# A change to a kernel

A Trainium2 kernel in raw Bass. Each change is traced through the code before it is run; then its result is given, and at the end why.

## The inputs

From the reference program:

~~~python
kernel_name = 'mk_xattn_ffn_d4_seqx_r8_3784f4'
~~~

The reference program's inputs, by name, type and shape:

~~~text
x: float32 [8, 256, 128]
ctx_1024: float32 [8, 512, 128]
fside_BxS2_0: float32 [8, 512]
mask_Bx1xSxS2_ik0: int32 [8, 1, 256, 512]
mask_BxS2_bf1: bool [8, 512]
L0_ffn_router_w: float32 [16, 128]
L0_ffn_router_b: float32 [16]
L0_ffn_w1: float32 [512, 128]
L0_ffn_b1: float32 [512]
L0_ffn_w2: float32 [128, 512]
L0_ffn_b2: float32 [128]
L1_xattn_Wv: float32 [128, 128]
L1_xattn_Wk: float32 [128, 128]
L1_xattn_Wq: float32 [128, 128]
L1_xattn_Wo: float32 [128, 128]
L1_xattn_bo: float32 [128]
L1_ffn_norm1_w: float32 [128]
L1_ffn_w1: float32 [512, 128]
L1_ffn_act_scale: float32 [1]
L1_ffn_act_bias: float32 [1]
L1_ffn_norm2_w: float32 [512]
L1_ffn_w2: float32 [128, 512]
L2_xattn_Wq: float32 [1024, 128]
L2_xattn_Wkv: float32 [2048, 128]
L2_xattn_Wout: float32 [128, 1024]
L2_xattn_b_out: float32 [128]
L2_ffn_wqkv: float32 [2, 128, 1536]
L2_ffn_q_scale: float32 [2, 64]
L2_ffn_k_scale: float32 [2, 64]
L2_ffn_wo: float32 [2, 512, 128]
L2_ffn_ln_g: float32 [2, 128]
L2_ffn_ln_b: float32 [2, 128]
L2_ffn_w1: float32 [2, 128, 682]
L2_ffn_b1: float32 [2, 682]
L2_ffn_w2: float32 [2, 341, 128]
L2_ffn_b2: float32 [2, 128]
L3_xattn_wq: float32 [128, 128]
L3_xattn_bq: float32 [128]
L3_xattn_wk: float32 [128, 128]
L3_xattn_bk: float32 [128]
L3_xattn_wv: float32 [128, 128]
L3_xattn_bv: float32 [128]
L3_xattn_wo: float32 [128, 128]
L3_xattn_bo: float32 [128]
L3_ffn_clip_x: float32 [1]
L3_ffn_clip_down: float32 [1]
L3_ffn_w_gate: float32 [352, 128]
L3_ffn_w_up: float32 [352, 128]
L3_ffn_w_down: float32 [128, 352]
~~~

## The kernel

This version passes the check below. Parts that the changes do not touch are left out, as marked.

~~~python
import numpy as np
import concourse.bass as bass
from concourse import mybir
from contextlib import ExitStack
F32 = mybir.dt.float32
BF16 = mybir.dt.bfloat16
I32 = mybir.dt.int32
U8 = mybir.dt.uint8
ACT = mybir.ActivationFunctionType
ALU = mybir.AluOpType
AX = mybir.AxisListType
P = 128
B = 8
D = 128
S = 256
KV = 512
TPB = S // P
CPB = KV // P
NT = B * TPB
PAIRS = B // 2
AHEAD = 2
HEADS = 16
LN_EPS = 1e-5
MAGIC = 12582912.0
class Signal:
    def __init__(self, nc, ctx, name):
        self.sem = ctx.enter_context(nc.semaphore(name))
        self.before = 0
    def after(self, n):
        return self.sem, n + self.before
class Ring:
# ... lines 32 to 54 left out
    def close(self, tail=0):
        total, size = self.lead + self.per * B + tail, len(self.banks)
        for n in range(size):
            for s in (self.filled[n], self.drained[n]):
                s.before += (total + size - 1 - n) // size
class Machine:
    def __init__(self, nc, ctx, dram):
        self.nc, self.dram = nc, dram
        self.signals = []
        def sig(name):
            self.signals.append(Signal(nc, ctx, name))
            return self.signals[-1]
# ... lines 67 to 74 left out
        self.normed = sig("normed")
# ... lines 76 to 116 left out
        self.zeroed = sig("zeroed")
        self.h_moved = sig("h_moved")
        self.s_filled = [sig("s_filled_even"), sig("s_filled_odd")]
        self.s_drained = [sig("s_drained_even"), sig("s_drained_odd")]
        self.st_filled = sig("st_filled")
# ... lines 122 to 128 stand in the diff
        self.first_keys_ones = sig("first_keys_ones")
        self.first_keys_filled = sig("first_keys_filled")
        self.first_keys_copied = sig("first_keys_copied")
        self.first_keys_step = sig("first_keys_step")
        self.first_keys_split = sig("first_keys_split")
# ... lines 134 to 145 stand in the diff
        self.bias_split = sig("bias_split")
        self.max_split = sig("max_split")
# ... lines 148 to 150 left out
        self.stack_landed = [sig(f"stack{n}_landed") for n in range(3)]
# ... lines 152 to 163 left out
CONSTS = [("minus_half", 64), ("ident", P), ("spread4", 4 * P), ("spread2", 8 * P),
          ("ones", P), ("band", 3 * P), ("shift", P), ("last", P),
# ... lines 166 to 168 left out
def load_constants(m, ctx):
# ... lines 170 to 197 left out
    for s in m.signals:
        s.before += {m.loaded: 32, m.tables_loaded: 0}.get(s, 2)
# ... lines 200 to 205 left out
class Norm:
# ... lines 207 to 229 left out
    def scale(self, dve, b, u, src):
        m = self.m
        for w, js in enumerate(self.halves):
            dve.wait_ge(*m.row_rstd.after(2 * b + w + 1))
            for j in js:
                dve.tensor_scalar(self.xn[u][:, j, :], src(j), self.mv[:, j, 0:1], self.rs[:, j:j + 1],
                                  ALU.subtract, ALU.mult).then_inc(m.normed.sem, 1)
# ... lines 237 to 242 left out
    def close(self, steps):
        m, t = self.m, self.tiles
        for s, n in ((m.row_stats, t), (m.row_moments, t), (m.var_eps, 2), (m.row_rstd, 2), (m.normed, t)):
            s.before += n * steps
def l0_cross_attention(m):
    nc, d, x, k = m.nc, m.dram, m.x, m.consts
    with ExitStack() as ctx:
        sb = lambda name, shape, dt=F32: sbuf(m, ctx, f"{name}_l0x", shape, dt)
# ... lines 251 to 260 left out
        first = lambda f: (0, 0, f - ring.lead)
# ... lines 262 to 264 left out
        with nc.Block() as block:
# ... lines 266 to 276 left out
            def _(pool):
                pool.memset(xnT[:, B * S:], 0.0).then_inc(m.zeroed.sem, 1)
# ... lines 279 to 305 left out
            def _(act):
# ... lines 307 to 311 left out
                act.wait_ge(*m.zeroed.after(1))
# ... lines 313 to 356 left out
        for s, n in ((m.streamed[0], 32 * (PAIRS + 1)), (m.streamed[1], 32 * PAIRS), (m.zeroed, 1), (m.h_moved, B + 2),
                     (m.scores_ready, NT + TPB), (m.max_ready, NT + TPB), (m.probs_ready, NT + TPB), (m.turned, NT),
                     (m.turned_copied, NT), (m.sums_inverted, B), (m.pv_done, B), (m.pv_copied, B)):
            s.before += n
def turn_all(m, pe, act, ring, first, src, dst, at0=0):
    for f in range(NT // 4):
        at = first(at0 + f)
        if pe is not None:
            pe.wait_ge(*m.normed.after(4 * f + 4))
# ... lines 366 to 372 left out
def l0_block_ffn(m):
# ... lines 374 to 380 left out
    with ExitStack() as ctx:
        sb = lambda name, shape, dt=F32: sbuf(m, ctx, f"{name}_l0f", shape, dt)
# ... lines 383 to 398 left out
        first = lambda f: (0, 0, f - ring.lead)
# ... lines 400 to 402 left out
        with nc.Block() as block:
# ... lines 404 to 415 left out
            def _(pool):
                pool.memset(chosenT[:], 0.0).then_inc(m.zeroed.sem, 1)
# ... lines 418 to 420 left out
            def _(dve):
# ... lines 422 to 426 left out
                dve.tensor_tensor(logits[:, :, 0:NB], ring.bank(*at[1:])[:, 0:NT * NB].rearrange("p (t n) -> p t n", n=NB),
                                  router_b[:].unsqueeze(1).to_broadcast([P, NT, NB]), ALU.add)\
# ... lines 429 to 457 left out
            def _(act):
# ... lines 459 to 466 left out
                act.wait_ge(*m.zeroed.after(1))
# ... lines 468 to 526 left out
        for s, n in ((m.loaded, 16 * (5 + HC)), (m.step, 2 * NT + 2), (m.zeroed, 1), (m.mask_ready, 1), (m.pv_done, STEPS), (m.pv_copied, STEPS),
                     (m.turned, STEPS), (m.x_updated, STEPS)):
            s.before += n
def head_attention(m, tag, hd, wq, wk, wv, wo, bo, bq=None, bk=None, bv=None, mask=None, key_mask=None, key_bias=None):
    nc, d, x, k = m.nc, m.dram, m.x, m.consts
    small = hd == D // HEADS
    G = 4 if small else 2
    NG = HEADS // G
    W = P // G
    NK = 1 if small else NG
    VW = HEADS * W
    VF = 1 if small else CPB * VW // 512
    UNITS = HEADS * TPB
# ... lines 540 to 542 left out
    masked = key_bias is None
# ... lines 544 to 548 left out
    K = Q + (0 if small else HEADS * S // 512)
# ... lines 550 to 552 left out
    after = {LAST: 2, SUMS: 3, OUT: 13} if small else {LAST: 1, SUMS: 2, OUT: 9}
# ... lines 554 to 561 left out
    assert max(after[f] for f in range(Q, V)) < UNITS - DEEP and max(after[f] for f in range(GROUP)) < UNITS - 1
    with ExitStack() as ctx:
        norm = Norm(m, ctx, NT, tag, buffers=1)
        sb = lambda name, shape, dt=F32: sbuf(m, ctx, f"{name}_{tag}", shape, dt)
# ... lines 566 to 571 left out
        q = [sb(f"q{u}", [P, HEADS, S], BF16 if small else F32) for u in range(2)]
        v = [sb(f"v{u}", [P, CPB, VW]) for u in range(2)]
        nmax = sb("nmax", [P, 2, UNITS])
        sums = sb("sums", [P, 2, TPB, HEADS])
        inv = sb("inv", [P, TPB * HEADS])
        inv_rest, nothing = sb("inv_rest", [P, TPB * HEADS]), sb("nothing", [P, TPB * HEADS])
        inv_parts = sb("inv_parts", [P, TPB, 3, HEADS], BF16)
# ... lines 579 to 584 left out
        if small:
            PAIR = HEADS // 2
            kT = [sb(f"kT{u}", [P, PAIR, KV], BF16) for u in range(2)]
# ... lines 588 to 593 left out
            first_zeros += [kT[0][:], zero[:], q[0][:]]
            later_zeros += [kT[1][:], q[1][:]]
            zeros += [q_all[:, B * S:]]
            STACK = [(0, 0, 0), (8, 0, 1), (16, 1, 0), (24, 1, 1), (48, 0, 2), (56, 2, 0)]
            NSTACK = 4 * len(STACK)
        else:
            wqk = sb("wqk", [P, HEADS, D])
# ... lines 601 to 626 left out
        if not small:
            folds = s_ps + t_ps
            QUART = HEADS // 4
# ... lines 630 to 637 left out
        first = lambda f: (0, 0, f - ring.lead)
# ... lines 639 to 644 left out
        with nc.Block() as block:
            @block.sync
            def _(sp):
# ... lines 648 to 657 left out
                def stream_bias(b, u):
                    sp.dma_start(bias_b[u][:], key_bias[0, bass.ds(b * KV, KV)].partition_broadcast(P)).then_inc(m.bias_moved[u].sem, 16)
                for u in range(2):
                    stream(u, u)
                    if key_bias is not None:
                        stream_bias(u, u)
                loads = [(wv_s[:], wv), (bo_s[:], bo)]
                if not small:
                    loads.append((wo_s[:], wo.rearrange("(g p) n -> p g n", p=P)))
                if key_mask is not None:
                    loads.append((key_u8[:, 0:B * KV], key_mask[0].partition_broadcast(P)))
                for dst, src in loads:
                    sp.dma_start(dst, src).then_inc(m.loaded.sem, 16)
                n = len(loads)
                if small:
                    sp.wait_ge(*m.zeroed.after(NPADDED))
# ... lines 674 to 683 left out
                def stack(i, u):
                    b = 2 * i + u + 1
                    sp.wait_ge(*m.parts_split.after(2 * b + 1))
                    for w in range(2):
                        for row, _, of_k in STACK:
                            sp.dma_start(kT[1 - u][64 * w + row:64 * w + row + hd, :, :], parts[64 * w:64 * w + 64, of_k, 0:KV])\
                                .then_inc(m.stacked[1 - u].sem, 16)
                    if isinstance(i, int):
                        sp.wait_ge(*m.zeroed.after(NFIRST))
                    sp.wait_ge(*m.parts_split.after(2 * b + 2))
                    for w in range(2):
                        for row, of_q, _ in STACK:
                            sp.dma_start(q[1 - u][64 * w + row:64 * w + row + hd, w:HEADS:2, :],
                                         parts[64 * w:64 * w + 64, of_q, KV:KV + S]).then_inc(m.stacked[1 - u].sem, 16)
                if small:
                    sp.wait_ge(*m.zeroed.after(NK0))
                    stack(-1, 1)
                    sp.wait_ge(*m.zeroed.after(NFIRST + NLATER))
                with sp.Fori(0, PAIRS) as i:
                    for u in range(2):
# ... lines 704 to 710 left out
                        if key_bias is not None:
                            sp.wait_ge(*m.max_ready.after(UNITS * (2 * i + u + 1)))
                            stream_bias(2 * i + u + AHEAD, u)
                for u in range(2):
                    sp.wait_ge(*m.streamed[u].after(per_load * (PAIRS + 1)))
                    if key_bias is not None:
# ... lines 717 to 720 left out
            def _(pool):
                for t in padded + first_zeros[:1]:
                    pool.memset(t, 0.0).then_inc(m.zeroed.sem, 1)
# ... lines 724 to 738 left out
                def split_inv(b):
                    part = lambda r: inv_parts[:, :, r, :]
                    heads = lambda t: t[:].rearrange("p (t h) -> p t h", h=HEADS)
# ... lines 742 to 749 left out
                if small:
                    pool.memset(first_zeros[1], 0.0).then_inc(m.zeroed.sem, 1)
                    pool.wait_ge(*m.zeroed.after(NK0))
                    pool.wait_ge(*ring.empty(*prepared(K)))
                    split(-1, 1, 0)
                    pool.memset(first_zeros[2], 0.0).then_inc(m.zeroed.sem, 1)
                    pool.wait_ge(*m.zeroed.after(NFIRST))
# ... lines 757 to 759 left out
                for t in later_zeros:
                    pool.memset(t, 0.0).then_inc(m.zeroed.sem, 1)
                pool.wait_ge(*m.zeroed.after(NFIRST + NLATER))
# ... lines 763 to 774 left out
            def _(dve):
# ... lines 776 to 824 left out
                def convert_mask(i, u):
# ... lines 826 to 829 left out
                    else:
                        of = key_u8[:, bass.ds(b * KV, KV)].unsqueeze(1)
# ... lines 832 to 875 left out
            def _(act):
                def drain(i, u, f, at, unused=False):
# ... lines 878 to 885 left out
                    if f == SUMS:
                        act.wait_ge(*ring.full(*at))
                        act.activation(invT[0:3 * HEADS, :], ring.bank(*at[1:])[0:3 * HEADS, 0:S], ACT.Copy).then_inc(ring.drains(*at[1:]), 1)
# ... lines 889 to 953 left out
            def _(pe):
                def fold_bias():
                    pe.wait_ge(*m.loaded.after(16 * NLOAD))
                    pe.matmul(t_ps[0][0:1, 0:D], k["ones"][0:1, 0:1], bo_s[:], start=True, stop=False)
# ... lines 958 to 975 left out
                def fill(i, u, f, at, unused=False):
# ... lines 977 to 982 left out
                    if f == SUMS:
                        pe.wait_ge(*m.inv_split.after(b + 1))
                        pe.wait_ge(*ring.free(*at))
                        for j in range(TPB):
                            ins = pe.matmul(bank[0:3 * HEADS, j * P:(j + 1) * P], inv_parts[:, j].rearrange("p r h -> p (r h)"), k["ident_bf"],
# ... lines 988 to 996 left out
                    elif f == OUT:
                        pe.wait_ge(*ring.free(*at))
                        pe.wait_ge(*ring.empty(at[0], at[1], at[2] + (order.index(OUT - 1) - order.index(OUT) if i is not PAIRS else -1)))
                        for j in range(TPB):
                            out = bank[:, j * D:(j + 1) * D]
                            pe.matmul(out, k["ones"][0:1, :], bo_s[:], start=True, stop=False)
# ... lines 1003 to 1024 left out
                def scores(i, u, n):
# ... lines 1026 to 1029 left out
                    pe.matmul(out, q[u][:, h, j * P:(j + 1) * P], kT[u][:, h // 2, :] if small else ctxT[u][:], start=True, stop=True)\
# ... lines 1031 to 1040 left out
                for f in range(TURNS):
                    at = first(T0 + f)
                    pe.wait_ge(*m.normed.after(4 * f + 4))
# ... lines 1044 to 1066 left out
                pe.wait_ge(*m.zeroed.after(NFIRST + NLATER))
# ... lines 1068 to 1100 left out
        for s, n in ((m.loaded, 16 * NLOAD), (m.step, NSTEP), (m.ready_made, 1), (m.qk_loaded, 16 * NQK),
                     (m.zeroed, NFIRST + NLATER), (m.streamed[0], per_load * (PAIRS + 1)),
# ... lines 1103 to 1110 left out
            s.before += n
# ... lines 1112 to 1119 left out
class FirstKeys:
    STACK = [(0, 0, 0), (8, 0, 1), (16, 1, 0), (24, 1, 1), (32, 0, 2), (40, 2, 0)]
    def __init__(self, m, tag):
        self.held = ExitStack()
        sb = lambda name, shape, dt=F32: sbuf(m, self.held, f"{name}_{tag}_first", shape, dt)
        self.m = m
        self.wk, self.bk, self.ctxT = sb("wk", [P, P]), sb("bk", [P, 1]), sb("ctxT", [P, 2 * KV])
        self.k_all, self.rest, self.zero = sb("k_all", [P, 2, KV]), sb("rest", [P, KV + S]), sb("zero", [P, KV])
        self.parts = sb("parts", [P, 3, KV + S], BF16)
# ... lines 1129 to 1138 stand in the diff
        m, HD = self.m, D // HEADS
        sp.dma_start(self.wk[:], self.w).then_inc(m.first_keys_loaded.sem, 16)
        sp.dma_start(self.ctxT[:], m.dram["ctxT"][:, 0:2 * KV]).then_inc(m.first_keys_loaded.sem, 16)
        if self.b is not None:
            sp.dma_start(self.bk[:], self.b.rearrange("o (p n) -> (o p) n", n=1)).then_inc(m.first_keys_loaded.sem, 16)
        if self.key_bias is not None:
            sp.dma_start(self.kb[:], self.key_bias).then_inc(m.first_bias_loaded.sem, 16)
# ... lines 1146 to 1152 stand in the diff
                    sp.dma_start(self.kT[b][64 * w + row:64 * w + row + HD, :, :], self.parts[64 * w:64 * w + 64, of_k, 0:KV])\
                        .then_inc(m.first_keys_landed.sem, 16)
            if self.key_bias is not None:
                if b == 0:
                    sp.wait_ge(*m.first_bias_moved.after(16))
                for w in range(2):
                    sp.dma_start(self.kT[b][64 * w + 48:64 * w + 51, :, :],
                                 self.kb_rows[3 * b:3 * b + 3, :].unsqueeze(1).to_broadcast([3, HEADS // 2, KV]))\
                        .then_inc(m.first_keys_landed.sem, 16)
    def tensor(self, pe, banks):
        m = self.m
        pe.wait_ge(*m.first_keys_loaded.after(self.loads))
        for b in range(2):
            pe.matmul(banks[b], self.wk[:], self.ctxT[:, b * KV:(b + 1) * KV], start=True, stop=True).then_inc(m.first_keys_filled.sem, 1)
    def scalar(self, act, banks):
        m = self.m
        if self.b is not None:
            act.wait_ge(*m.first_keys_loaded.after(self.loads))
# ... lines 1171 to 1174 left out
            else:
                act.activation(self.k_all[:, b, :], banks[b], ACT.Identity, bias=self.bk[:, 0:1]).then_inc(m.first_keys_copied.sem, 1)
# ... lines 1177 to 1184 stand in the diff
            pool.wait_ge(*m.first_bias_loaded.after(16))
            split_parts(pool, m.first_keys_step, 0, self.kb[:], lambda r: self.kb_parts[:, r, :], self.kb_rest[:], self.zero[0:B, :],
                        m.first_bias_split)
            at = 3
        for b in range(2):
            pool.wait_ge(*m.first_keys_copied.after(b + 1))
            if b:
                pool.wait_ge(*self.landed[0])
            split_parts(pool, m.first_keys_step, at + 3 * b, self.k_all[:, b, :], lambda r: self.parts[:, r, 0:KV], self.rest[:, 0:KV],
# ... lines 1194 to 1200 stand in the diff
def pair_attention(m, tag, wq, wk, wv, wo, bo, bq=None, bk=None, bv=None, mask=None, mask_t=None, key_bias=None):
    nc, d, x, k = m.nc, m.dram, m.x, m.consts
    HD, PP = D // HEADS, HEADS // 2
    T = B * PP
    LEAD = 7
    NST, NV = 3, 2
    biased, masked = key_bias is not None, mask is not None
    MASKED = -1e20
    first = m.first_keys
    STACK = first.STACK
    R1 = 48 + (3 if biased else 0)
    R2 = R1 + 3
    STACKED = 16 * (4 * len(STACK) + (2 if biased else 0))
# ... lines 1214 to 1229 left out
    with ExitStack() as ctx:
        sb = lambda name, shape, dt=F32: sbuf(m, ctx, f"{name}_{tag}", shape, dt)
# ... lines 1232 to 1239 left out
        kT = first.kT + [sb("kT2", [P, PP, KV], BF16)]
        q = [sb(f"q{u}", [P, PP, S], BF16) for u in range(NST)]
        bo_all = sb("bo_all", [P, D])
        v = [sb(f"v{u}", [P, CPB, HEADS * 32]) for u in range(NV)]
# ... lines 1244 to 1250 left out
        inv = sb("inv", [P, TPB, HEADS])
# ... lines 1252 to 1259 left out
        if biased:
# ... lines 1261 to 1269 left out
        CTX_PARTS = [range(2, 3), range(3, 5), range(5, B)]
        ctx_landed = lambda b: [m.ctx_landed[n].after(16) for n, part in enumerate(CTX_PARTS) if b in part][0]
# ... lines 1272 to 1278 stand in the diff
        def split_q(eng, step, at):
            split(eng, step, at, q_all[:], lambda r: parts[:, r, KV:], rest[:, KV:], zero[:, 0:S], m.q_split)
        with nc.Block() as block:
            @block.sync
            def _(sp):
# ... lines 1284 to 1291 left out
                    sp.dma_start(maskT_i[b % 2][:], mask_t[b * KV:(b + 1) * KV, :].rearrange("(c p) t -> p c t", p=P))\
                        .then_inc(m.mask_t_landed[b % 2].sem, 16)
# ... lines 1294 to 1302 stand in the diff
                            .then_inc(m.stack_landed[b % NST].sem, 16)
                    if biased:
                        sp.dma_start(kT[b % NST][64 * w + 48:64 * w + 51, :, :],
                                     kb_rows[3 * b:3 * b + 3, :].unsqueeze(1).to_broadcast([3, PP, KV]))\
                            .then_inc(m.stack_landed[b % NST].sem, 16)
# ... lines 1308 to 1318 stand in the diff
                    for w in range(2):
                        sp.dma_start(q[b % NST][64 * w + R1:64 * w + R2, 4 * half:4 * half + 4, :], mT[n % 2][12 * w:12 * w + 12, :])\
# ... lines 1321 to 1326 left out
                for dst, src in ((wo_s, wo), (bo_s, bo)):
                    sp.dma_start(dst[:], src).then_inc(m.loaded.sem, 16)
# ... lines 1329 to 1336 stand in the diff
                load_ctx(0)
# ... lines 1338 to 1348 stand in the diff
                    if masked:
                        sp.wait_ge(*m.mask_ready.after(b - 1))
# ... lines 1351 to 1367 left out
            def _(pool):
# ... lines 1369 to 1373 left out
                def convert_mask(b):
                    pool.wait_ge(*landed(m.mask_landed, b, 16))
                    if b >= 2:
                        for n in range(2):
                            pool.wait_ge(*m.s_drained[n].after(2 * PP * (b - 1)))
                    pool.tensor_scalar(mask_b[b % 2][:], mask_i[b % 2][:], 0.0, MASKED, ALU.is_equal, ALU.mult).then_inc(m.mask_ready.sem, 1)
                def convert_mask_t(b):
                    pool.wait_ge(*landed(m.mask_t_landed, b, 16))
                    if b >= 2:
                        pool.wait_ge(*m.st_filled.after(2 * PP * (b - 1)))
                    pool.tensor_scalar(maskT_b[b % 2][:], maskT_i[b % 2][:], 0.0, MASKED, ALU.is_equal, ALU.mult)\
                        .then_inc(m.mask_t_ready.sem, 1)
                def split_keys(b):
                    pool.wait_ge(*is_drained(K, b, 0))
                    pool.wait_ge(*stack_landed(b - 1))
                    if b == 2:
                        pool.wait_ge(*first.landed[1])
                    split_k(pool, m.pool_step, 6 * (b - 2) + 3)
                def split_queries(b):
                    pool.wait_ge(*is_drained(Q, b, 0))
                    if b == 1:
                        pool.wait_ge(*stack_landed(0))
                    split_q(pool, m.pool_step, 6 * (b - 1))
                def add_bias(b):
                    pool.wait_ge(*m.normed.after(TPB * (b + 1)))
                    if b == 0:
                        pool.wait_ge(*m.bo_spread.after(1))
                    rows = x[:, TPB * b:TPB * (b + 1), :]
                    pool.tensor_tensor(rows, rows, bo_all[:].unsqueeze(1).to_broadcast([P, TPB, D]), ALU.add).then_inc(m.bias_added.sem, 1)
# ... lines 1403 to 1411 left out
                power(0, 1, 1)
                power(1, 2, 2)
# ... lines 1414 to 1421 stand in the diff
                for u in range(NV):
                    pool.memset(v[u][:].rearrange("p c (h w) -> p (c h) w", w=32)[:, :, HD:HD + 1], 1.0).then_inc(m.zeroed.sem, 1)
                power(2, B, 3)
# ... lines 1425 to 1433 stand in the diff
                        order.append((8 * b - 18, split_keys, (b,)))
                        order.append((8 * b - 15.1, split_queries, (b,)))
# ... lines 1436 to 1442 left out
            def _(dve):
# ... lines 1444 to 1451 left out
                def scale(b):
# ... lines 1453 to 1455 left out
                    for j in range(TPB):
                        dve.tensor_scalar(xn[b % 2][:, j, :], x[:, TPB * b + j, :], mv[:, b, j, 0:1], rs[:, b, j:j + 1],
                                          ALU.subtract, ALU.mult).then_inc(m.normed.sem, 1)
                def maximum(t, j, w):
                    b, p = divmod(t, PP)
# ... lines 1461 to 1472 left out
                def normalise(b, j):
# ... lines 1474 to 1477 left out
                    dve.tensor_tensor(on[:, j, :].rearrange("p (h e) -> p h e", e=HD), heads[:, :, 0:HD],
                                      inv[:, j, :].unsqueeze(2).to_broadcast([P, HEADS, HD]), ALU.mult).then_inc(m.misc_drained.sem, 1)
                def add_output(b):
                    dve.wait_ge(*is_filled(OUT, b, 0))
                    dve.wait_ge(*m.bias_added.after(b + 1))
# ... lines 1483 to 1490 stand in the diff
                if bq is not None:
                    dve.tensor_scalar(bq_s[:], bq_s[:], SC, None, ALU.mult).then_inc(m.ready_made.sem, 1)
# ... lines 1493 to 1495 left out
                if bv is not None:
                    dve.wait_ge(*m.loaded.after(NLOAD))
                    dve.tensor_scalar(bv_all[:], k["ones"], bv_s[:, 0:1], None, ALU.mult).then_inc(m.ready_made.sem, 1)
# ... lines 1499 to 1513 left out
            def _(act):
# ... lines 1515 to 1526 left out
                def drain(job, b, half):
# ... lines 1528 to 1546 left out
                    if job == V:
                        if b >= NV:
                            act.wait_ge(*m.pv_done.after(4 * (b - NV + 1)))
                        else:
                            act.wait_ge(*m.zeroed.after(2 * NV))
                        act.activation(v[b % NV][:].rearrange("p c (h w) -> p (c h) w", w=32)[:, :, 0:HD],
                                       misc[:].rearrange("p (n e) -> p n e", e=HD), ACT.Copy).then_inc(drained, 1)
                    if job == MX:
                        n = 2 * b + half
                        if n >= 2:
                            act.wait_ge(*landed(m.max_moved, n - 2, 32))
                        act.activation(mT[n % 2][:], misc[0:24, 0:S], ACT.Copy).then_inc(drained, 1)
                    if job == ONT:
                        act.activation(onT[:], misc[:, 0:S], ACT.Copy).then_inc(drained, 1)
# ... lines 1561 to 1568 stand in the diff
                act.activation(bo_all[:], misc[:, 0:D], ACT.Copy).then_inc(m.bo_spread.sem, 1)
                for t in range(-LEAD, LAST_SLOT + 1):
                    for j in range(2):
                        before = t - 1 + j
                        if 0 <= before < T:
                            exponential(before, 1 - j)
# ... lines 1575 to 1580 left out
            def _(pe):
                def fill(job, b, half):
# ... lines 1583 to 1585 left out
                    if (job, b) == (XT, 1):
                        pe.wait_ge(*m.bo_spread.after(1))
                    if job == XT:
                        pe.wait_ge(*m.normed.after(TPB * (b + 1)))
# ... lines 1590 to 1619 left out
                def transposed_scores(t, j):
                    b, p = divmod(t, PP)
# ... lines 1622 to 1629 left out
                    if j == 0 and p % 4 == 0:
                        pe.wait_ge(*landed(m.max_moved, 2 * b + p // 4, 32))
                    for e in range(2):
                        c = 2 * j + e
                        for w in range(2):
                            rows = slice(64 * w, 64 * w + R2)
                            ins = pe.matmul(st_ps[j][:, w, e * S:(e + 1) * S], kT[b % NST][rows, p, c * P:(c + 1) * P], q[b % NST][rows, p, :],
                                            start=not masked, stop=not masked or e == 1)
                    ins.then_inc(m.st_filled.sem, 1)
                def scores(t, j):
                    b, p = divmod(t, PP)
                    if p == 0 and j == 0:
                        pe.wait_ge(*stack_landed(b))
                        if b < 2:
                            pe.wait_ge(*first.landed[b])
                    for w in range(2):
                        if 2 * t + j >= 1:
                            pe.wait_ge(*m.s_drained[w].after(2 * t + j))
                        rows = slice(64 * w, 64 * w + R1)
                        pe.matmul(s_ps[w][:], q[b % NST][rows, p, j * P:(j + 1) * P], kT[b % NST][rows, p, :], start=True, stop=True)\
                            .then_inc(m.s_filled[w].sem, 1)
                def outputs(group, c):
# ... lines 1652 to 1658 left out
                    for hh in range(4):
                        ins = pe.matmul(pv_ps[32 * hh:32 * hh + 32, 0:S], v[b % NV][:, c, (4 * g + hh) * 32:(4 * g + hh + 1) * 32],
# ... lines 1661 to 1667 left out
                if bv is None:
                    pe.matmul(misc[:, 0:D], k["ones"][0:1, :], bo_s[:], start=True, stop=True).then_inc(m.bo_turned.sem, 1)
                else:
                    pe.wait_ge(*m.ready_made.after(2))
                    pe.matmul(misc[:, 0:D], k["ones"][0:1, :], bo_s[:], start=True, stop=False)
                    pe.matmul(misc[:, 0:D], bv_all[:], wo_s[:], start=False, stop=True).then_inc(m.bo_turned.sem, 1)
                for t in range(-LEAD, LAST_SLOT + 1):
                    for j in range(2):
# ... lines 1676 to 1679 left out
                        if t >= 2 and (t - 2) // 2 < T // 2:
                            outputs((t - 2) // 2, 2 * (t % 2) + j)
# ... lines 1682 to 1689 stand in the diff
                     (m.s_filled[0], 2 * T), (m.s_filled[1], 2 * T), (m.s_drained[0], 2 * T), (m.s_drained[1], 2 * T),
                     (m.st_filled, 2 * T), (m.exp_done, 2 * T), (m.pv_done, T // 2), (m.pv_copied, T // 2),
                     (m.misc_filled, len(jobs)), (m.misc_drained, len(jobs)),
                     (m.sums_inverted, NT), (m.ready_made, 2 if bq is not None else 0)):
            s.before += n
# ... lines 1695 to 1701 stand in the diff
    first.held.close()
def l1_cross_attention(m):
# ... lines 1704 to 1710 left out
def l3_cross_attention(m):
    d = m.dram
    pair_attention(m, "l3x", d["L3_xattn_wq"], d["L3_xattn_wk"], d["L3_xattn_wv"], d["L3_xattn_wo"], d["L3_xattn_bo"],
                   bq=d["L3_xattn_bq"], bk=d["L3_xattn_bk"], bv=d["L3_xattn_bv"], key_bias=d["time_bias"])
def l1_bit_ffn(m):
# ... lines 1716 to 1721 left out
    with ExitStack() as ctx:
        sb = lambda name, shape, dt=F32: sbuf(m, ctx, f"{name}_l1f", shape, dt)
# ... lines 1724 to 1750 left out
        with nc.Block() as block:
# ... lines 1752 to 1772 left out
            def _(dve):
# ... lines 1774 to 1789 left out
                def quantise(s, n, at, tiles, rows, src, weight, r, dst, summed, width):
                    dve.tensor_tensor(r[:, rows, :], src[:, rows, :], weight[:].unsqueeze(1).to_broadcast([P, tiles, width]), ALU.mult)\
# ... lines 1792 to 1816 left out
                dve.wait_ge(*m.normed.after(NT))
# ... lines 1818 to 1835 left out
            def _(act):
                for j in range(NT):
                    act.wait_ge(*m.normed.after(j + 1))
# ... lines 1839 to 1870 left out
            def _(pe):
                pe.wait_ge(*m.ready_made.after(1))
                pe.matmul(w_ps[:], k["ones"], wsum[:], start=True, stop=True).then_inc(m.max_spread.sem, 1)
# ... lines 1874 to 1908 left out
        for s, n in ((m.loaded, 96), (m.ready_made, 2), (m.max_spread, 1), (m.step, SETUP + 6 + NT + ROW_STEPS * STEPS),
# ... lines 1910 to 1913 left out
            s.before += n
# ... lines 1915 to 1930 left out
def local_attention(m, layer):
    nc, d, x, k = m.nc, m.dram, m.x, m.consts
    NH, HD = 8, 64
    INNER = NH * HD
    NG = NH // 2
# ... lines 1936 to 1947 left out
    after = {QK: 1, QK + 1: 1, QK + 2: 2, QK + 3: 2, LAST: 1, SUMS: 2, TURN: 1, TURN + 1: 3, TURN + 2: 3, TURN + 3: 4, SPREAD: 5,
             SPREAD + 1: 5, V: 4, V + 1: 6, OUT: 6}
# ... lines 1950 to 1956 left out
    with ExitStack() as ctx:
        sb = lambda name, shape, dt=F32: sbuf(m, ctx, f"{name}_l2a{layer}", shape, dt)
# ... lines 1959 to 1971 left out
        kT = [sb(f"kT{u}", [P, NG, S]) for u in range(2)]
# ... lines 1973 to 1976 left out
        inv_parts = sb("inv_parts", [P, TPB, 3, HEADS], BF16)
# ... lines 1978 to 1986 left out
        first = lambda f: (0, 0, f - ring.lead)
# ... lines 1988 to 1993 left out
        def other_half(eng, j, w):
            for hf in range(2):
                to, of = slice(32 * hf, 32 * hf + 32), slice(32 - 32 * hf, 64 - 32 * hf)
                eng.tensor_tensor(other[:, j, w, :, to], qk[:, j, w, :, of], tb[:, w, j, to].unsqueeze(1).to_broadcast([P, NH, 32]),
                                  ALU.mult).then_inc(m.rotated.sem, 1)
        with nc.Block() as block:
# ... lines 2000 to 2008 left out
            def _(pool):
                zeros = [hT[:, B * S:], o[1][:], nothing[:], inv_parts[:], invT[:]] + [t[:] for t in q]
                for t in zeros:
                    pool.memset(t, 0.0).then_inc(m.zeroed.sem, 1)
                pool.memset(sums[:, 1], 1.0).then_inc(m.zeroed.sem, 1)
                pool.wait_ge(*m.ready_made.after(6))
                pool.sem_inc(m.passed.sem, 1)
                pool.wait_ge(*m.zeroed.after(8))
# ... lines 2017 to 2053 left out
            def _(dve):
                shift_tokens(m, None, dve, None, ring, first, hb)
                dve.wait_ge(*m.loaded.after(64))
                for w, (a, bb) in enumerate((("rot_qa", "rot_qb"), ("rot_ka", "rot_kb"))):
                    sc = lambda lo, n: scales[:, w, lo:lo + n].unsqueeze(1).to_broadcast([P, TPB, n])
# ... lines 2059 to 2066 left out
                dve.wait_ge(*m.zeroed.after(8))
# ... lines 2068 to 2074 left out
                def own_part(b, j, at):
# ... lines 2076 to 2080 left out
                    dve.tensor_tensor(own[:, j], qk[:, j], ta[:, :, j, :].unsqueeze(2).to_broadcast([P, 2, NH, HD]), ALU.mult)\
                        .then_inc(m.step.sem, 1)
                def normalise(b, j):
# ... lines 2084 to 2094 left out
                    dve.tensor_tensor(heads, heads, rn[:, j * 2 * NH:(j + 1) * 2 * NH].unsqueeze(2).to_broadcast([P, 2 * NH, HD]),
                                      ALU.mult).then_inc(m.normed.sem, 1)
# ... lines 2097 to 2162 left out
            def _(act):
# ... lines 2164 to 2168 left out
                def drain(i, u, f, at, unused=False):
# ... lines 2170 to 2184 left out
                    if TURN <= f < V and (f - TURN) % 2:
                        j = (f - TURN) // 2
                        act.wait_ge(*ring.full(*at))
                        act.activation(kT[1 - u][:, :, j * P:(j + 1) * P], ring.bank(*at[1:])[:].rearrange("p (g t) -> p g t", t=P), ACT.Copy)\
# ... lines 2189 to 2192 left out
                    if f == SUMS:
                        act.wait_ge(*ring.full(*at))
                        act.activation(invT[0:3 * HEADS, :], ring.bank(*at[1:])[0:3 * HEADS, 0:S], ACT.Copy).then_inc(ring.drains(*at[1:]), 1)
# ... lines 2196 to 2203 left out
                act.wait_ge(*m.zeroed.after(8))
# ... lines 2205 to 2242 left out
            def _(pe):
# ... lines 2244 to 2256 left out
                pe.wait_ge(*m.zeroed.after(8))
                def fill(i, u, f, at, prepares=None, unused=False):
# ... lines 2259 to 2271 left out
                    elif f < V:
                        j, w = divmod(f - TURN, 2)
                        pe.wait_ge(*m.normed.after(TPB * (b + 1) + j + 1))
# ... lines 2275 to 2283 left out
                    elif f == SUMS:
                        pe.wait_ge(*m.inv_split.after(b + 1))
                        pe.wait_ge(*ring.free(*at))
                        for j in range(TPB):
                            ins = pe.matmul(bank[0:3 * HEADS, j * P:(j + 1) * P], inv_parts[:, j].rearrange("p r h -> p (r h)"), k["ident_bf"],
# ... lines 2289 to 2317 left out
                def scores(i, u, n):
                    out = s_ps[n % DEEP]
                    pe.matmul(out[:, 0:P], q[u][:, n, 0:P], kT[u][:, n // 2, 0:P], start=True, stop=True)
                    pe.matmul(out[:, P:BAND], q[u][:, n, P:S], kT[u][:, n // 2, :], start=True, stop=True)\
# ... lines 2322 to 2355 left out
        for s, n in ((m.loaded, 64), (m.ready_made, 8), (m.step, CHAIN * B), (m.inv_step, 3 * (B + 1)),
                     (m.inv_split, B + 1), (m.unshifted, 1), (m.zeroed, 8), (m.h_moved, B + 1),
                     (m.h_squared, TPB * B), (m.rotated, 4 * TPB * B), (m.squares_ready, TPB * B), (m.powers_ready, TPB * B),
                     (m.normed, TPB * B), (m.scores_ready, NH * B), (m.max_ready, TPB * NH * B),
                     (m.probs_ready, TPB * NH * B), (m.turned, NH * B), (m.turned_copied, NH * B), (m.sums_inverted, B + 1)):
            s.before += n
def gelu_ffn(m, layer):
# ... lines 2363 to 2371 left out
    with ExitStack() as ctx:
        sb = lambda name, shape, dt=F32: sbuf(m, ctx, f"{name}_l2f{layer}", shape, dt)
# ... lines 2374 to 2390 left out
        first = lambda f: (0, 0, f - ring.lead)
        assert PAIRS == NB
        with nc.Block() as block:
            @block.sync
            def _(sp):
                loads = [(w1[:], d["L2_ffn_w1"][layer]), (b2[:], d["L2_ffn_b2"][layer].rearrange("(p o) -> p o", o=1)),
                         (lg[:], d["L2_ffn_ln_g"][layer].rearrange("(p o) -> p o", o=1)),
                         (lb[:], d["L2_ffn_ln_b"][layer].rearrange("(p o) -> p o", o=1))]
                for c, r in enumerate(ROWS):
                    loads.append((w2[0:r, c, :], d["L2_ffn_w2"][layer, c * P:c * P + r, :]))
                    for w in range(2):
                        lo = w * HID + c * P
                        loads.append((b1[0:r, w, c:c + 1], d["L2_ffn_b1"][layer, lo:lo + r].rearrange("(p o) -> p o", o=1)))
                assert len(loads) == NLOAD
                for dst, src in loads:
# ... lines 2406 to 2459 left out
            def _(pe):
                shift_tokens(m, pe, None, None, ring, first, hb)
                for f in range(TURNS):
                    at = first(SHIFTS + f)
                    pe.wait_ge(*m.normed.after(4 * f + 4))
# ... lines 2465 to 2499 left out
        for s, n in ((m.loaded, 16 * NLOAD), (m.unshifted, 1), (m.pv_done, NB), (m.pv_copied, NB), (m.turned, NB), (m.x_updated, NB)):
            s.before += n
def l2_local_transformer(m):
    nc, x = m.nc, m.x
    m.first_keys = FirstKeys(m, "l3x")
    with ExitStack() as ctx:
        norm = Norm(m, ctx, NT, "l2t", buffers=1, dummies=TPB)
        y, m.y_padded = norm.xn[0], norm.padded[0]
        with nc.Block() as block:
# ... lines 2509 to 2512 left out
            def _(dve):
                norm.vector(dve, 0, 0, lambda j: x[:, j, :])
                dve.memset(m.y_padded[:, 0:TPB, :], 0.0).then_inc(m.zeroed.sem, 1)
                dve.wait_ge(*m.normed.after(NT))
                dve.wait_ge(*m.zeroed.after(1))
        m.zeroed.before += 1
# ... lines 2519 to 2529 left out
        m.step.before += 1
def l3_quantised_ffn(m):
    nc, d, x, k = m.nc, m.dram, m.x, m.consts
    I = 352
# ... lines 2534 to 2539 left out
    with ExitStack() as ctx:
        sb = lambda name, shape, dt=F32: sbuf(m, ctx, f"{name}_l3f", shape, dt)
# ... lines 2542 to 2548 left out
        clips, sig = sb("clips", [P, 2]), sb("sig", [P, 2])
# ... lines 2550 to 2560 left out
        with nc.Block() as block:
            @block.sync
            def _(sp):
                loads = [(wd[:], d["L3_ffn_w_down"]), (clips[:, 0:1], d["L3_ffn_clip_x"][0, :].partition_broadcast(P)),
# ... lines 2565 to 2571 left out
                sp.wait_ge(*m.loaded.after(16 * len(loads)))
# ... lines 2573 to 2576 left out
            def _(dve):
# ... lines 2578 to 2619 left out
                dve.wait_ge(*m.normed.after(NT))
# ... lines 2621 to 2644 left out
                with dve.Fori(0, NB // 2) as i:
                    for u in range(2):
                        n = 2 * i + u
                        dve.wait_ge(*m.pv_done.after(n + 1))
                        dve.tensor_tensor(part[u][:], y_ps[u][:].rearrange("p (t d) -> p t d", d=D),
                                          dB[:].unsqueeze(1).to_broadcast([P, TB, D]), ALU.mult).then_inc(m.pv_copied.sem, 1)
# ... lines 2651 to 2831 left out
~~~

## The check

Each version is built for the chip and then run in the instruction-level simulator with its race detector on. The run must end, and the outputs must be finite and agree with the reference within bounds. A version can fail by a data race, a semaphore race, a deadlock, NaN or inf, wrong values, a read of memory that it has not written, or a refusal by the build. The simulator fills memory that was never written with NaN and refuses most reads of bytes that still belong to an earlier tile.

## Change 1, to the kernel above

~~~diff
--- before.py
+++ after.py
@@ -122,7 +122,6 @@
         self.exp_done = sig("exp_done")
         self.misc_filled = sig("misc_filled")
         self.misc_drained = sig("misc_drained")
-        self.kT_ready = sig("kT_ready")
         self.first_keys_loaded = sig("first_keys_loaded")
         self.first_bias_loaded = sig("first_bias_loaded")
         self.first_keys_zeroed = sig("first_keys_zeroed")
@@ -134,12 +133,10 @@
         self.first_bias_split = sig("first_bias_split")
         self.first_bias_moved = sig("first_bias_moved")
         self.first_keys_landed = sig("first_keys_landed")
-        self.q_ready = sig("q_ready")
         self.bo_turned = sig("bo_turned")
         self.bo_spread = sig("bo_spread")
         self.bias_added = sig("bias_added")
         self.bias_loaded = sig("bias_loaded")
-        self.ones_ready = sig("ones_ready")
         self.ones_moved = sig("ones_moved")
         self.k_split = sig("k_split")
         self.q_split = sig("q_split")
@@ -1129,10 +1126,12 @@
         self.kT = [sb(f"kT{b}", [P, HEADS // 2, KV], BF16) for b in range(2)]
         self.kb, self.kb_rest, self.kb_parts = sb("kb", [B, KV]), sb("kb_rest", [B, KV]), sb("kb_parts", [B, 3, KV], BF16)
         self.kb_rows = sb("kb_rows", [3 * B, KV], BF16)
+        self.ones = sb("ones", [3, KV], BF16)
     def takes(self, wk, bk=None, key_bias=None):
         self.w, self.b, self.key_bias = wk, bk, key_bias
         self.loads = 32 + (16 if bk is not None else 0)
-        self.moves = 16 * (2 * len(self.STACK) + (2 if key_bias is not None else 0))
+        self.moves = 16 * (2 * len(self.STACK) + (4 if key_bias is not None else 2))
+        self.ones_row = 51 if key_bias is not None else 48
         self.all_split = self.m.first_keys_split.after(2)
         self.landed = [self.m.first_keys_landed.after(self.moves * (b + 1)) for b in range(2)]
     def sync(self, sp):
@@ -1146,7 +1145,12 @@
             sp.wait_ge(*m.first_bias_split.after(1))
             sp.dma_start(self.kb_rows[:], self.kb_parts[:]).then_inc(m.first_bias_moved.sem, 16)
         for b in range(2):
-            sp.wait_ge(*m.first_keys_ones.after(b + 1))
+            if b == 0:
+                sp.wait_ge(*m.first_keys_ones.after(1))
+            for w in range(2):
+                r = 64 * w + self.ones_row
+                sp.dma_start(self.kT[b][r:r + 3, :, :], self.ones[:].unsqueeze(1).to_broadcast([3, HEADS // 2, KV]))\
+                    .then_inc(m.first_keys_landed.sem, 16)
             sp.wait_ge(*m.first_keys_split.after(b + 1))
             for w in range(2):
                 for row, _, of_k in self.STACK:
@@ -1177,8 +1181,7 @@
     def gpsimd(self, pool):
         m = self.m
         pool.memset(self.zero[:], 0.0).then_inc(m.first_keys_zeroed.sem, 1)
-        for b in range(2):
-            pool.memset(self.kT[b][:], 1.0).then_inc(m.first_keys_ones.sem, 1)
+        pool.memset(self.ones[:], 1.0).then_inc(m.first_keys_ones.sem, 1)
         pool.wait_ge(*m.first_keys_zeroed.after(1))
         at = 0
         if self.key_bias is not None:
@@ -1194,7 +1197,7 @@
                         self.zero[:], m.first_keys_split)
     def close(self):
         m, biased = self.m, self.key_bias is not None
-        for s, n in ((m.first_keys_loaded, self.loads), (m.first_bias_loaded, 16 * biased), (m.first_keys_zeroed, 1), (m.first_keys_ones, 2),
+        for s, n in ((m.first_keys_loaded, self.loads), (m.first_bias_loaded, 16 * biased), (m.first_keys_zeroed, 1), (m.first_keys_ones, 1),
                      (m.first_keys_filled, 2), (m.first_keys_copied, 2), (m.first_keys_step, 6 + 3 * biased), (m.first_keys_split, 2),
                      (m.first_bias_split, int(biased)), (m.first_bias_moved, 16 * biased), (m.first_keys_landed, 2 * self.moves)):
             s.before += n
@@ -1272,7 +1275,8 @@
         ctx_of = lambda b: ctxT[:, (b - 2) * KV:(b - 1) * KV] if b >= 2 else first.ctxT[:, b * KV:(b + 1) * KV]
         landed = lambda sems, b, per: sems[b % len(sems)].after(per * (b // len(sems) + 1))
         QUERIES = 16 * 2 * len(STACK)
-        stack_landed = lambda b: m.stack_landed[b % NST].after(STACKED * (b // NST + (b % NST == 2)) + (QUERIES if b % NST < 2 else 0))
+        ONES = [2 * biased, 2 * biased, 2 + 2 * biased]
+        stack_landed = lambda b: m.stack_landed[b % NST].after(STACKED * (b // NST + (b % NST == 2)) + (QUERIES if b % NST < 2 else 0) + 16 * ONES[b % NST])
         split = split_parts
         def split_k(eng, step, at):
             split(eng, step, at, k_all, lambda r: parts[:, r, 0:KV], rest[:, 0:KV], zero[:], m.k_split)
@@ -1294,9 +1298,7 @@
                 def stack_k(b, w):
                     if w == 0:
                         sp.wait_ge(*m.k_split.after(b - 1))
-                        if b < NST:
-                            sp.wait_ge(*m.kT_ready.after(1))
-                        else:
+                        if b >= NST:
                             sp.wait_ge(*m.st_filled.after(2 * PP * (b - NST + 1)))
                     for row, _, of_k in STACK:
                         sp.dma_start(kT[b % NST][64 * w + row:64 * w + row + HD, :, :], parts[64 * w:64 * w + 64, of_k, 0:KV])\
@@ -1308,11 +1310,17 @@
                 def stack_q(b, w):
                     if w == 0:
                         sp.wait_ge(*m.q_split.after(b + 1))
-                        if biased and 0 < b < NST:
-                            sp.wait_ge(*m.q_ready.after(b))
                     for row, of_q, _ in STACK:
                         sp.dma_start(q[b % NST][64 * w + row:64 * w + row + HD, :, :], parts[64 * w:64 * w + 64, of_q, KV:])\
                             .then_inc(m.stack_landed[b % NST].sem, 16)
+                def set_ones(n):
+                    for w in range(2):
+                        if n == 2:
+                            sp.dma_start(kT[n][64 * w + R1:64 * w + R2, :, :], first.ones[:].unsqueeze(1).to_broadcast([3, PP, KV]))\
+                                .then_inc(m.stack_landed[n].sem, 16)
+                        if biased:
+                            sp.dma_start(q[n][64 * w + 48:64 * w + 51, :, :], first.ones[:, 0:S].unsqueeze(1).to_broadcast([3, PP, S]))\
+                                .then_inc(m.stack_landed[n].sem, 16)
                 def move_max(b, half):
                     n = 2 * b + half
                     sp.wait_ge(*is_drained(MX, b, half))
@@ -1329,8 +1337,7 @@
                 if bv is not None:
                     sp.dma_start(bv_s[:], bv.rearrange("o (p n) -> (o p) n", n=1)).then_inc(m.loaded.sem, 16)
                 sp.dma_start(wv_s[:], wv).then_inc(m.loaded.sem, 16)
-                if biased:
-                    sp.wait_ge(*m.ones_ready.after(1))
+                set_ones(0)
                 sp.wait_ge(*m.q_split.after(1))
                 stack_q(0, 1)
                 sp.wait_ge(*stack_landed(0))
@@ -1338,11 +1345,13 @@
                 if masked:
                     load_mask_t(0)
                     load_mask(1)
+                set_ones(1)
                 stack_q(1, 0)
                 stack_q(1, 1)
                 load_ctx(1)
                 if masked:
                     load_mask_t(1)
+                set_ones(2)
                 move_max(0, 0)
                 load_ctx(2)
                 for b in range(2, B):
@@ -1414,8 +1423,6 @@
                 if masked:
                     convert_mask(0)
                 pool.wait_ge(*m.normed.after(2 * TPB))
-                if biased:
-                    pool.memset(q[1][:], 1.0).then_inc(m.q_ready.sem, 1)
                 for u in range(NV):
                     pool.memset(v[u][:], 0.0).then_inc(m.zeroed.sem, 1)
                 pool.wait_ge(*m.zeroed.after(NV))
@@ -1425,9 +1432,6 @@
                 split_queries(1)
                 if masked:
                     convert_mask_t(0)
-                pool.memset(kT[2][:], 1.0).then_inc(m.kT_ready.sem, 1)
-                if biased:
-                    pool.memset(q[2][:], 1.0).then_inc(m.q_ready.sem, 1)
                 order = []
                 for b in range(B):
                     if b >= 2:
@@ -1483,8 +1487,6 @@
                     rows = x[:, TPB * b:TPB * (b + 1), :]
                     dve.tensor_tensor(rows, misc[:, 0:S].rearrange("p (t e) -> p t e", e=D), rows, ALU.add).then_inc(m.misc_drained.sem, 1)
                 moments(0, 1)
-                if biased:
-                    dve.memset(q[0][:], 1.0).then_inc(m.ones_ready.sem, 1)
                 scale(0)
                 moments(1, 2)
                 dve.wait_ge(*m.qk_loaded.after(NQK))
@@ -1561,8 +1563,6 @@
                 drain(XT, 0, 0)
                 drain(Q, 0, 0)
                 act.wait_ge(*m.q_split.after(1))
-                if biased:
-                    act.wait_ge(*m.ones_ready.after(1))
                 for row, of_q, _ in STACK:
                     act.dma_start(q[0][row:row + HD, :, :], parts[0:64, of_q, KV:]).then_inc(m.stack_landed[0].sem, 16)
                 act.wait_ge(*m.bo_turned.after(1))
@@ -1682,8 +1682,7 @@
                         if 2 * t + j in filled_at:
                             fill(*filled_at[2 * t + j])
         for s, n in ((m.loaded, NLOAD), (m.qk_loaded, NQK), (m.row_stats, NT), (m.row_moments, NT), (m.var_eps, 3), (m.row_rstd, 3),
-                     (m.normed, NT), (m.ones_ready, int(biased)), (m.kT_ready, 1), (m.q_ready, (NST - 1) * biased),
-                     (m.zeroed, 2 * NV), (m.bo_turned, 1), (m.bo_spread, 1), (m.bias_added, B),
+                     (m.normed, NT),                      (m.zeroed, 2 * NV), (m.bo_turned, 1), (m.bo_spread, 1), (m.bias_added, B),
                      (m.step, 3), (m.pool_step, 6 * (B - 1) - 3), (m.k_split, B - 2), (m.q_split, B),
                      (m.inv_step, 6 * B), (m.max_split, 2 * B), (m.max_moved[0], 32 * B), (m.max_moved[1], 32 * B),
                      (m.mask_ready, B if masked else 0), (m.mask_t_ready, B if masked else 0),
@@ -1695,7 +1694,7 @@
         for s in m.ctx_landed[:len(CTX_PARTS)]:
             s.before += 16
         for n, s in enumerate(m.stack_landed):
-            s.before += STACKED * len(range(n, B, NST)) - (STACKED - QUERIES if n < 2 else 0)
+            s.before += STACKED * len(range(n, B, NST)) - (STACKED - QUERIES if n < 2 else 0) + 16 * ONES[n]
         if masked:
             for s in m.mask_landed + m.mask_t_landed:
                 s.before += 16 * (B // 2)
~~~

### Trace

1. The diff, in order.
- Signals `kT_ready`, `q_ready`, `ones_ready` go.
- `FirstKeys` gains `ones`, `[3, KV]` BF16; `moves` grows by two DMAs per b; `ones_row` is 51 or 48.
- `sync`: per b, two DMAs of ones into `kT[b]` on `first_keys_landed`; the wait on `first_keys_ones` stays for b=0 only.
- `gpsimd`: two memsets of `kT[b]` become one memset of `ones`; `close` counts 1.
- `pair_attention`: `ONES`, larger `stack_landed` targets, and `set_ones(n)` DMAs into `kT[2]` and `q[n]` on `stack_landed[n]`.
- Waits and memsets for `q[0..2]` and `kT[2]` go on SP, Pool, DVE and ACT; the closing sums follow.

2. Removed signals: are uses left? The removed lines hold the setters of `ones_ready` (DVE), `q_ready` and `kT_ready` (Pool), and their waits in `stack_k`, `stack_q`, the SP prologue and ACT. The closing list drops all three. No printed use remains.

3. Rows once filled by the full memset: who writes them now? `STACK` starts at 0, 8, 16, 24, 32, 40 with HD = 128/16 = 8, so rows 0..47 of each half are written. Biased: `kT` rows 48..50 come from `kb_rows`, and rows 51..53 from ones. `R1` = 51 and `R2` = 54. `transposed_scores` reads rows 64w..64w+53 and `scores` reads 64w..64w+50. In `q`, 48..50 come from `set_ones` and 51..53 from `move_max`. Without a bias, `R1` = 48, `R2` = 51, `ones_row` = 48, and `q` needs no ones. Every row read has a writer.

4. Operands. `self.ones[:].unsqueeze(1).to_broadcast([3, HEADS // 2, KV])` has source [3, 8, 512] and destination rows r..r+2 by 8 by 512. Partitions sit in dim 0 on both sides, and the repeat is on the source only, which the Trainium skill's DMA page allows. Dtypes are both BF16, so no cast falls on an SP DMA. `first.ones[:, 0:S]` gives [3, 8, 256] against `q` with S = 256. Legal. `ones` adds 1 KiB per partition; a total cannot be formed.

5. Does `ones` exist before its readers? Pool does `memset(self.ones[:], 1.0)` with +1, SP waits for 1 before the b=0 DMAs, and the b=1 DMAs follow on the same issuing engine, so the memset is complete. `set_ones` runs in a later block, and `held` is closed at the end of `pair_attention`. Closed.

6. `stack_landed` counts, biased. `QUERIES` = 16·12 = 192 and `STACKED` = 16·(24+2) = 416. n=0: 2 ones DMAs + 6 from ACT + 6 from SP = 14 → 224; the target for b=0 is 0 + 192 + 32 = 224. n=1: 2 + 12 = 14 → 224, matching. n=2: 4 ones + 26 = 30 → 480; the target for b=2 is 416 + 64 = 480. b=3: 416 + 192 + 32 = 640 = 224 + 416. The last, b=7 on n=1: 832 + 192 + 32 = 1056 = 224 + 2·416. Closing sum for n=1: 3·416 − 224 + 32 = 1056. All agree.

7. Can a `stack_landed` wait be met by other increments? On n=0 all 224 belong to b=0, and b=3's key stack waits first for `st_filled`, which comes after PE's wait on `stack_landed(0)`. On n=2 the ones DMAs are issued before b=2's and are all inside its total. Nothing foreign arrives before these waits on the printed lines.

8. `first_keys_landed`, biased. `moves` = 16·(12 + 4) = 256 per b: 2 ones + 12 stack + 2 bias = 16 DMAs. `landed[0]` = base + 256 and `landed[1]` = base + 512; `close` adds 2·256. The totals agree.

9. Is everything that can raise it to 256 from b=0 alone? SP runs: wait ones; 2 ones DMAs into `kT[0]`; wait `first_keys_split.after(1)`; 12 stack DMAs reading `parts`; wait `first_bias_moved`; 2 bias DMAs. Then b=1: the guard `if b == 0` skips the wait, so 2 ones DMAs into `kT[1]` are issued at once, each +16 on `first_keys_landed`. Only after that comes `sp.wait_ge(*m.first_keys_split.after(2))`.

10. What did the earlier order give? Split 2 is made by Pool after `if b: pool.wait_ge(*self.landed[0])`. In the old code the first b=1 DMA stood behind `first_keys_split.after(2)`, hence behind Pool's pass of `landed[0]`. Its old wait on `first_keys_ones.after(2)` ordered nothing there. So the old b=1 increments could not reach the semaphore before that wait was met.

11. Now 18 DMAs (16 of b=0, 2 of b=1) can be in flight against one wait for 256. If two b=0 stack DMAs are late, 14·16 + 2·16 = 256 meets the wait. Does issue order on SP close this? The Trainium skill's DMA page says completion is not FIFO per issuing engine, and it warns about exactly this shape: with two DMAs in flight on one semaphore, the later one's completions fill the count. A 3-partition transfer uses few engines, and its remaining increments are posted at once by the sequencer, which makes early counts easy. Nothing in the code orders b=1's ones DMAs after Pool's wait.

12. The consequence behind that wait: Pool's `split_parts` for b=1 rewrites `self.parts[:, r, 0:KV]` while b=0's stack DMAs may still read it. That is a data race too, but it exists only through the ambiguous wait.

13. Does the unbiased form avoid it? There `moves` = 16·14 and b=1's 2 ones DMAs are issued right after b=0's 12 stack DMAs, with the same missing order. The l3 use is biased in any case.

14. Other removed waits: ACT's `q[0]` DMAs write rows 0..47, disjoint from ones rows 48..50, so no memset is left to order against. `stack_k` for b=2 writes rows 0..50 and ones rows 51..53, also disjoint. Closed.

15. Weighing: rows, shapes and totals hold. The single fault is the wait on `landed[0]`, which b=1's ones increments can meet in place of b=0's; it is present on every schedule as an unordered increment. The expected report is a semaphore race on `first_keys_landed`, with the data race on `parts` as its lesser form.

Verdict before the run: it fails with a semaphore race (chance of passing: 6 in 100).

### Result

The version failed with a semaphore race.

~~~text
SemaphoreRace: Pool (I-765) waits for semaphore $184 first_keys_landed >= 226, which can be met by SP (I-714) (incremented it to 18), SP (I-715) (incremented it to 34), SP (I-717) (incremented it to 50), SP (I-718) (incremented it to 66), SP (I-719) (incremented it to 82), SP (I-720) (incremented it to 98), SP (I-721) (incremented it to 114), SP (I-722) (incremented it to 130), SP (I-723) (incremented it to 146), SP (I-724) (incremented it to 162), SP (I-725) (incremented it to 178), SP (I-726) (incremented it to 194), SP (I-727) (incremented it to 210), SP (I-728) (incremented it to 226) and also by SP (I-717) (incremented it to 50), SP (I-718) (incremented it to 66), SP (I-719) (incremented it to 82), SP (I-720) (incremented it to 98), SP (I-721) (incremented it to 114), SP (I-722) (incremented it to 130), SP (I-723) (incremented it to 146), SP (I-724) (incremented it to 162), SP (I-72
~~~

## Trying a fix

Steps 9 to 13 found it. Pool's 226 is base 2 plus 16·14, the unbiased `landed[0]`; I-714 to I-728 reach it, and the cut alternative starts at I-717. The b=1 ones must follow `first_keys_split.after(2)`. The `stack_landed` totals need no such mend.

~~~diff
--- before.py
+++ after.py
@@ -1148,9 +1148,9 @@
             if b == 0:
                 sp.wait_ge(*m.first_keys_ones.after(1))
+            sp.wait_ge(*m.first_keys_split.after(b + 1))
             for w in range(2):
                 r = 64 * w + self.ones_row
                 sp.dma_start(self.kT[b][r:r + 3, :, :], self.ones[:].unsqueeze(1).to_broadcast([3, HEADS // 2, KV]))\
                     .then_inc(m.first_keys_landed.sem, 16)
-            sp.wait_ge(*m.first_keys_split.after(b + 1))
             for w in range(2):
                 for row, _, of_k in self.STACK:
~~~

Split 2 comes after Pool's wait on `landed[0]`, so every b=1 increment now follows that wait. PE's later wait for the same count is safe, because those increments also follow the ones it counts. Counts and space stay as they were, and split 1 needs no ones DMA, so no cycle arises. What remains is a fault hidden behind the first, most likely around `set_ones` and its left-out neighbours; the printed totals and rows speak against one. Chance of passing: 87 in 100.

The patched version passed the check.

The run confirms that the reported race is gone and that no second fault stood behind it in the check; the patched version was not run on a chip. The patch cures the fault. "The b=1 ones must follow `first_keys_split.after(2)`" is too strong: an SP wait on `landed[0]` before them would also give the order. The patch also holds b=0's ones DMAs behind split 1, which the fault did not need.

## Why change 1 failed

The rule that decides the case is in the Trainium skill's DMA page: DMAs in flight on one semaphore can fill each other's count, with stale data observed on trn2. In the passing kernel, b=1's first DMA on this semaphore stood behind the second split, which Pool signals only after its wait on the first stage. A chip could let Pool rewrite `parts` under b=0's reads (not run).

The trace in hindsight. Step 11 decided it, after steps 9 and 10 set up the order. The arithmetic was done on the biased instance, "14·16 + 2·16 = 256"; the reported wait is the unbiased one, where twelve stack DMAs and b=1's two ones DMAs make 224 above the base (the message is cut before it could name those two, so they are inferred from the code). Step 13 had named that form. Step 11 supposed late stack DMAs, while the printed alternative leaves out the ones DMAs I-714 and I-715. The `parts` race of step 12 is the consequence of the same wait, and the patched version closes it, since no b=1 increment can come before Pool has passed that wait. The creation of the unbiased instance lies in left-out lines.

To carry over. When a change puts new DMAs on a completion semaphore that counts in stages, check that every later stage's DMA is ordered after the wait on the earlier stage, or after all the increments which that wait counts; with neither order, its increments can stand in for missing ones.
